# A change to a kernel

A Trainium2 kernel in raw Bass. Each change is traced through the code before it is run; then its result is given, and at the end why.

## The kernel

This version passes the check below. Parts that the changes do not touch are left out, as marked.

~~~python
from contextlib import ExitStack
import concourse.bass as bass
from concourse import mybir
F32 = mybir.dt.float32
F32R = mybir.dt.float32r
ALU = mybir.AluOpType
ACT = mybir.ActivationFunctionType
AX = mybir.AxisListType
P = 128
BANK = 512
EPS = 1e-5
HALF_ROOT = -0.5
E_BASE = 2.718281828459045
def build(nc, x, ctx_in, w_q, w_kv, w_out, gamma, beta, w_g, b_g, w_1, b_1, w_3, b_3, w_2, b_2, out):
    B, S, D = x.shape
    M = ctx_in.shape[1]
    INNER = w_q.shape[1]
    DH = 64
    H = INNER // DH
    PAIRS = H // 2
    E = w_1.shape[0]
    FF = w_1.shape[2]
    FC = FF // P
    T = B * S // P
    TB = S // P
    HM = H * M
    CH = -(-HM // P)
    N = B * S
    SCALE = DH ** -0.5
    assert D == P and TB * P == BANK and E == 8
    ctx = ExitStack()
    with ctx:
        def sb(name, shape, dt=F32):
            return ctx.enter_context(nc.sbuf_tensor(name, shape, dt))
        def sem(name):
            return ctx.enter_context(nc.semaphore(name))
        psum = ctx.enter_context(nc.psum_tensor("psum", [P, 8, BANK], F32))
        ident = sb("ident", [P, P])
# ... lines 39 to 43 left out
        wkv_sb = sb("wkv_sb", [P, 2 * INNER])
        wout_sb = sb("wout_sb", [P, PAIRS, P])
        wg_sb = sb("wg_sb", [P, E])
        bg_sb = sb("bg_sb", [P, E])
        VECS = 2 * E * FC + E + 2
        vec_rows = sb("vec_rows", [VECS, P])
        vecs = sb("vecs", [P, VECS])
        b13T = vecs[:, 0:2 * E * FC].rearrange("p (a n) -> p a n", a=2)
        b2T = vecs[:, 2 * E * FC:2 * E * FC + E]
        gamma_sb = vecs[:, VECS - 2:VECS - 1]
        beta_sb = vecs[:, VECS - 1:VECS]
        ctxT = sb("ctxT", [P, B * M])
        wqT = sb("wqT", [P, PAIRS, P])
        kT = sb("kT", [P, PAIRS, B * M])
        vT = sb("vT", [P, PAIRS, B * M])
        g_hi = sb("g_hi", [P, B, HM], F32R)
        g_lo = sb("g_lo", [P, B, HM], F32R)
        voT = sb("voT", [P, B, HM])
        vo = sb("vo", [P, B, CH, P])
# ... lines 63 to 65 left out
        xn = sb("xn", [P, T, P])
        xnT = sb("xnT", [P, T, P])
        xn_hi = sb("xn_hi", [P, T, P], F32R)
        xn_lo = sb("xn_lo", [P, T, P], F32R)
        NP_ = 4
        prob = sb("prob", [P, NP_, HM])
        probT = sb("probT", [P, 2, CH, P])
        negmax = sb("negmax", [P, T, H])
        rowsum = sb("rowsum", [P, T, H])
        x2 = sb("x2", [P, T, P])
        xf = sb("xf", [P, T, P])
        xfT = sb("xfT", [P, N])
        xf_hi = sb("xf_hi", [P, N], F32R)
        xf_lo = sb("xf_lo", [P, N], F32R)
        lg = sb("lg", [P, TB, E])
        pr = sb("pr", [P, TB, E])
# ... lines 82 to 90 left out
        comb_dram = nc.dram_tensor("comb_scratch", [E, N], F32, kind="Internal")
# ... lines 92 to 96 left out
        HB = 4
# ... lines 98 to 102 left out
        ld = {n: sem("ld_" + n) for n in ("x0", "x1", "ctx", "wq", "wk", "wv", "wout", "router", "vecs")}
# ... lines 104 to 106 left out
        pre_mm = sem("pre_mm")
        pre_act = sem("pre_act")
        pre_dve = sem("pre_dve")
        ln_stat = sem("ln_stat")
        ln_mv = sem("ln_mv")
        ln_pool = sem("ln_pool")
        ln_out = sem("ln_out")
        xn_split = sem("xn_split")
        s_mm = sem("s_mm")
        s_dve = sem("s_dve")
        s_sub = sem("s_sub")
        s_exp = sem("s_exp")
        s_rcp = sem("s_rcp")
        s_norm = sem("s_norm")
        t_used = sem("t_used")
        st_mm = sem("st_mm")
        st_free = sem("st_free")
        pv_mm = sem("pv_mm")
        x2_ok = sem("x2_ok")
        xf_hi_ok = sem("xf_hi_ok")
        xf_lo_ok = sem("xf_lo_ok")
        r_act = sem("r_act")
        r_exp1 = sem("r_exp1")
        r_dve = sem("r_dve")
        r_pr = sem("r_pr")
# ... lines 132 to 152 left out
        PER = BANK // (B * M)
        kv_groups = [range(i, min(i + PER, PAIRS)) for i in range(0, PAIRS, PER)]
        h_groups = [(par, g) for g in kv_groups for par in range(2)]
        def head_cols(a, b, par, g):
            return a[:, b, :].rearrange("p (k two m) -> p two k m", two=2, m=M)[:, par, g.start:g.stop, :]
        def bank_heads(bank, b, g):
            return bank[:, 0:len(g) * B * M].rearrange("p (h b m) -> p h b m", b=B, m=M)[:, :, b, :]
        plan = [("ctxT", 0)] + [("kT", i) for i in range(len(kv_groups))] + [("wqT", i) for i in range(PAIRS // 4)]
        plan += [("g", i) for i in range(len(h_groups))] + [("vT", i) for i in range(len(kv_groups))] + [("vecs", 0)]
        plan += [("voT", i) for i in range(len(h_groups))]
        emptied_by = {"ctxT": "a", "vecs": "a", "wqT": "a", "kT": "a", "vT": "a", "g": "ad", "voT": "a"}
        PB = 8
        def empties(n, who):
            return sum(who in emptied_by[k] for k, _ in plan[:n + 1])
        place = {key: n for n, key in enumerate(plan)}
        ROUTE_AT = {T - 3: "xfT", T - 2: "logits"}
        FIRST_ORDER = [(0, 0), (1, 0), (2, 0), (0, 1), (1, 1), (2, 1), (3, 0), (3, 1)]
        FIRST_DONE = [1 + max(j for j, (c, _) in enumerate(FIRST_ORDER) if c == k) for k in range(FC)]
        LAG_T = 3
        ORDER = [(j // 2, j % 2) for j in range(2 * FC)]
        stage = [("xnT", b) for b in range(B)]
        vo_groups = [(b, range(i, min(i + 4, CH))) for b in range(B) for i in range(0, CH, 4)]
        stage += [("vo", i) for i in range(len(vo_groups))]
        pt_groups = [range(i, min(i + 4, CH)) for i in range(0, CH, 4)]
        for t in range(T):
            stage += [("pT", t, i) for i in range(len(pt_groups))] + [("y", t)]
# ... lines 179 to 181 left out
        slot = {key: n for n, key in enumerate(stage)}
        def stage_bank(key):
            return psum[:, 6 + slot[key] % 2, :]
        def rows(c):
            return min(P, HM - c * P)
        RANKED = 2 + 2 * TB
# ... lines 188 to 202 left out
            def load_expert(e):
                for c in range(FC):
                    cols = slice(c * P, (c + 1) * P)
                    if not isinstance(e, int) or e > 0:
                        sp.wait_ge(w_split, FC * e + (c + 1 - FC))
                    sp.dma_start(w_raw[:, c, 0, :], w_1[bass.ds(e, 1), :, cols].rearrange("a k n -> (a k) n")).then_inc(raw_ok[c], 16)
                    sp.dma_start(w_raw[:, c, 1, :], w_3[bass.ds(e, 1), :, cols].rearrange("a k n -> (a k) n")).then_inc(raw_ok[c], 16)
                    sp.dma_start(w_raw[:, c, 2, :], w_2[bass.ds(e, 1), cols, :].rearrange("a k n -> (a k) n")).then_inc(raw_ok[c], 16)
# ... lines 211 to 227 left out
        def _(pool):
# ... lines 229 to 240 left out
            def rstd_step(tiles):
                n = groups[0]
                groups[0] += 1
                pool.wait_ge(ln_mv, TB * (n + 1))
                pool.tensor_scalar(rstd[:, tiles], mv[:, tiles, 1], EPS, None, ALU.add).then_inc(ln_pool, 1)
                pool.wait_ge(ln_pool, 2 * n + 1)
                pool.tensor_tensor(rstd[:, tiles], rstd[:, tiles], neg_half[:, tiles], ALU.pow).then_inc(ln_pool, 1)
            first, second = slice(0, TB), slice(TB, T)
            for tiles in (first, second, first, second):
                rstd_step(tiles)
            def lo_part(e, c):
                pool.wait_ge(hi_w, FC * e + (c + 1))
                pool.tensor_tensor(w_lo[:, c, :, :], w_raw[:, c, :, :], w_hi[:, c, :, :].bitcast(F32),
                                   ALU.subtract).then_inc(w_split, 1)
            for b in range(B):
                half = slice(b * TB, (b + 1) * TB)
                pool.wait_ge(st_free, slot[("xnT", b)] + 1)
                pool.tensor_scalar(xn_hi[:, half, :], xnT[:, half, :], 1.0, 1.0, ALU.mult, ALU.mult).then_inc(xn_split, 1)
            for c in range(FC):
                lo_part(0, c)
            def add_x(t):
                pool.wait_ge(st_free, slot[("y", t)] + 1)
                pool.tensor_tensor(x2[:, t, :], x_sb[:, t, :], xf[:, t, :], ALU.add).then_inc(x2_ok, 1)
            for t in range(T):
                pool.wait_ge(s_rcp, t + 1)
                pool.tensor_tensor(prob[:, t % NP_, :].rearrange("p (h m) -> p h m", h=H),
                                   prob[:, t % NP_, :].rearrange("p (h m) -> p h m", h=H),
                                   rowsum[:, t, :].rearrange("p (h o) -> p h o", o=1).broadcast_to([P, H, M]),
                                   ALU.mult).then_inc(s_norm, 1)
                if t >= LAG_T:
                    add_x(t - LAG_T)
            add_x(T - LAG_T)
            rstd_step(first)
            for t in range(T - LAG_T + 1, T):
                add_x(t)
                if t == T - 2:
                    pool.wait_ge(st_free, slot[("xfT", 0)] + 1)
                    pool.tensor_scalar(xf_hi[:, 0:BANK], xfT[:, 0:BANK], 1.0, 1.0, ALU.mult, ALU.mult).then_inc(xf_hi_ok, 1)
            rstd_step(second)
            pool.wait_ge(st_free, slot[("xfT", 1)] + 1)
            pool.tensor_scalar(xf_hi[:, BANK:N], xfT[:, BANK:N], 1.0, 1.0, ALU.mult, ALU.mult).then_inc(xf_hi_ok, 1)
            pool.wait_ge(r_pr, 2)
            pool.tensor_tensor(expo[1][:, :, :], euler[:, :, :], expo[1][:, :, :], ALU.pow).then_inc(r_exp1, 1)
            pool.wait_ge(acc_z, 1)
            pool.sem_inc(acc_ok, 2)
            def accumulate(e):
                for b in range(B):
                    pool.wait_ge(y_used, 2 * e + (b + 3))
                    pool.wait_ge(acc_ok, 2 * e + (b + 1))
                    pool.tensor_tensor(acc[:, b, :], acc[:, b, :], y_c[:, b, :], ALU.add).then_inc(acc_ok, 1)
# ... lines 291 to 303 left out
        def _(act):
# ... lines 305 to 307 left out
            for n, (kind, i) in enumerate(plan):
                bank = psum[:, n % PB, :]
                act.wait_ge(pre_mm, n + 1)
                if kind == "ctxT":
                    ins = act.activation(ctxT[:, :], bank[:, 0:B * M], ACT.Copy)
                elif kind == "vecs":
                    ins = act.activation(vecs[:, :], bank[:, 0:VECS], ACT.Copy)
                elif kind == "wqT":
                    ins = act.activation(wqT[:, 4 * i:4 * i + 4, :], bank.rearrange("p (a d) -> p a d", d=P), ACT.Copy)
                elif kind in ("kT", "vT"):
                    g = kv_groups[i]
                    ins = act.activation((kT if kind == "kT" else vT)[:, g.start:g.stop, :],
                                         bank[:, 0:len(g) * B * M].rearrange("p (a m) -> p a m", a=len(g)), ACT.Copy)
                else:
                    par, g = h_groups[i]
                    dst, scale = (g_hi, SCALE) if kind == "g" else (voT, 1.0)
                    for b in range(B):
                        ins = act.activation(head_cols(dst, b, par, g), bank_heads(bank, b, g), ACT.Copy, scale=scale)
                ins.then_inc(pre_act, 1)
            act.wait_ge(pre_act, len(plan))
            for b in range(B):
                act.wait_ge(st_mm, slot[("xnT", b)] + 1)
                act.activation(xnT[:, TB * b:TB * b + TB, :], stage_bank(("xnT", b)).rearrange("p (a d) -> p a d", d=P),
                               ACT.Identity, scale=gamma_sb, bias=beta_sb).then_inc(st_free, 1)
            def logits_of(b):
                return stage_bank(("logits", b))[:, 0:TB * E].rearrange("p (t e) -> p t e", e=E)
            def w_hi_part(e, c, past=None):
                act.wait_ge(raw_ok[c], 48 * e + 48)
                if past is not None:
                    act.wait_ge(g2_ok, HB + past)
                elif not isinstance(e, int) or e > 0:
                    act.wait_ge(g2_ok, HB + 2 * FC * e + (2 * c + 2 - 2 * FC))
                act.activation(w_hi[:, c, :, :], w_raw[:, c, :, :], ACT.Copy).then_inc(hi_w, 1)
            def empty_stage(key, dst, src):
                act.wait_ge(st_mm, slot[key] + 1)
                act.activation(dst, src, ACT.Copy).then_inc(st_free, 1)
            def exps(t):
                act.wait_ge(s_sub, t + 1)
                act.activation(prob[:, t % NP_, :], prob[:, t % NP_, :], ACT.Exp).then_inc(s_exp, 1)
            exps(0)
            for i, (b, g) in enumerate(vo_groups):
                act.wait_ge(st_mm, slot[("vo", i)] + 1)
                full = [c for c in g if rows(c) == P]
                src = stage_bank(("vo", i)).rearrange("p (a d) -> p a d", d=P)
                ins = act.activation(vo[:, b, full[0]:full[-1] + 1, :], src[:, 0:len(full), :], ACT.Copy)
                if len(full) < len(g):
                    c = g[-1]
                    ins = act.activation(vo[0:rows(c), b, c, :], src[0:rows(c), len(full), :], ACT.Copy)
                ins.then_inc(st_free, 1)
            exps(1)
            for c in range(FC):
                w_hi_part(0, c)
            exps(2)
            for t in range(T):
                for i, g in enumerate(pt_groups):
                    if i == len(pt_groups) - 1 and t + LAG_T < T:
                        exps(t + LAG_T)
                    act.wait_ge(st_mm, slot[("pT", t, i)] + 1)
                    if i == 0 and t >= 2:
                        act.wait_ge(st_mm, slot[("y", t - 2)] + 1)
                    full = [c for c in g if rows(c) == P]
                    src = stage_bank(("pT", t, i)).rearrange("p (a d) -> p a d", d=P)
                    ins = act.activation(probT[:, t % 2, full[0]:full[-1] + 1, :], src[:, 0:len(full), :], ACT.Copy)
                    if len(full) < len(g):
                        c = g[-1]
                        ins = act.activation(probT[0:rows(c), t % 2, c, :], src[0:rows(c), len(full), :], ACT.Copy)
                    ins.then_inc(st_free, 1)
                empty_stage(("y", t), xf[:, t, :], stage_bank(("y", t))[:, 0:P])
                if t in ROUTE_AT:
                    if ROUTE_AT[t] == "logits":
                        empty_stage(("logits", 0), lg[:, :, :], logits_of(0))
                        act.wait_ge(r_pr, 1)
                        act.activation(pr[:, :, :], pr[:, :, :], ACT.Exp).then_inc(r_act, 1)
                    else:
                        empty_stage(("xfT", 0), xfT[:, 0:BANK], stage_bank(("xfT", 0)))
            act.preload_act_table(ACT.Silu)
            def experts(e, first, last):
                if not first:
                    hi_part(2 * FC * e - 1, (2 * FC - 1) % HB)
                act.activation(b1_now[:, :], b13T[:, 0, bass.ds(FC * e, FC)], ACT.Copy).then_inc(b1_ok, 1)
                for j, (c, _) in enumerate(FIRST_ORDER if first else ORDER):
                    u = 2 * FC * e + j
                    act.wait_ge(g1a, u + 1)
                    act.wait_ge(gate_ok, u + 1)
                    if j == 0:
                        act.wait_ge(b1_ok, e + 1)
                    act.activation(silu[:, j % 2, :], psum[:, j % 2, :], ACT.Silu,
                                   bias=b1_now[:, c:c + 1]).then_inc(silu_ok, 1)
                    if j > 0:
                        hi_part(u - 1, (j - 1) % HB)
                    if first and j == 1:
                        empty_stage(("xfT", 1), xfT[:, BANK:N], stage_bank(("xfT", 1)))
                    elif first and j == 2:
                        empty_stage(("logits", 1), logit[1][:, :, :], logits_of(1))
                    elif first and j in (4, 6):
                        b = (j - 4) // 2
                        empty_stage(("combT", b), combT[:, b * BANK:(b + 1) * BANK], stage_bank(("combT", b))[0:E, :])
                    if j in (1, 3) and not first:
                        w_hi_part(e, FC // 2 + j // 2)
                    elif j in (5, 7) and not last:
                        w_hi_part(e + 1, j // 2 - FC // 2, past=(FIRST_DONE[j // 2 - FC // 2] if first else None))
            def hi_part(u, slot_h):
                act.wait_ge(gate_ok, u + 3)
                act.wait_ge(g2_ok, u + 1)
                act.activation(h_hi[:, slot_h, :], h[:, slot_h % 2, :], ACT.Copy).then_inc(hhi_ok, 1)
# ... lines 413 to 418 left out
        def _(dve):
            def copy_bank(n, kind, i):
                bank = psum[:, n % PB, :]
                dve.wait_ge(pre_mm, n + 1)
                par, g = h_groups[i]
                dve.wait_ge(pre_act, empties(n, "a"))
                for b in range(B):
                    ins = dve.scalar_tensor_tensor(
                        out=head_cols(g_lo, b, par, g), in0=bank_heads(bank, b, g), scalar=SCALE,
                        in1=head_cols(g_hi, b, par, g).bitcast(F32), op0=ALU.mult, op1=ALU.subtract)
                ins.then_inc(pre_dve, 1)
            stat, normed = [0], [0]
            def ln_stats(src, tiles):
                for t in tiles:
                    dve.bn_stats(stats[:, t, :], src[:, t, :]).then_inc(ln_stat, 1)
                    stat[0] += 1
                for k, t in enumerate(tiles):
                    dve.wait_ge(ln_stat, stat[0] - len(tiles) + k + 1)
                    dve.bn_aggr(mv[:, t, :], stats[:, t, :]).then_inc(ln_mv, 1)
            def ln_apply(n, src, dst, tiles):
                dve.wait_ge(ln_pool, 2 * n + 2)
                for t in tiles:
                    dve.tensor_scalar(dst[:, t, :], src[:, t, :], mv[:, t, 0:1], rstd[:, t:t + 1],
                                      ALU.subtract, ALU.mult).then_inc(ln_out, 1)
# ... lines 443 to 450 left out
            ln_apply(1, x_sb, xn, second)
            dve.wait_ge(ln_out, 2 * TB)
            ln_stats(xn, second)
            ln_apply(2, xn, xn, first)
            ln_apply(3, xn, xn, second)
            for n, (kind, i) in enumerate(plan):
                if kind == "g":
                    copy_bank(n, kind, i)
            for b in range(B):
                half = slice(b * TB, (b + 1) * TB)
                dve.wait_ge(xn_split, b + 1)
                dve.tensor_tensor(xn_lo[:, half, :], xnT[:, half, :], xn_hi[:, half, :].bitcast(F32),
                                  ALU.subtract).then_inc(s_dve, 1)
            def scores(t):
                return psum[:, 3 * (t % 2):3 * (t % 2) + 3, :].rearrange("p a n -> p (a n)")[:, 0:HM].rearrange("p (h m) -> p h m", h=H)
            def heads(t):
                return prob[:, t % NP_, :].rearrange("p (h m) -> p h m", h=H)
            chain = [B]
            def sums(t):
                dve.wait_ge(s_exp, t + 1)
                dve.tensor_reduce(rowsum[:, t, :], heads(t), AX.X, ALU.add).then_inc(s_dve, 1)
                chain[0] += 1
                dve.wait_ge(s_dve, chain[0])
                dve.reciprocal(rowsum[:, t, :], rowsum[:, t, :]).then_inc(s_rcp, 1)
            for t in range(T):
                dve.wait_ge(s_mm, t + 1)
                dve.tensor_reduce(negmax[:, t, :], scores(t), AX.X, ALU.max, negate=True).then_inc(s_dve, 1)
                chain[0] += 1
                dve.wait_ge(s_dve, chain[0])
                if t >= NP_:
                    dve.wait_ge(st_mm, slot[("pT", t - NP_, len(pt_groups) - 1)] + 1)
                dve.tensor_tensor(heads(t), scores(t),
                                  negmax[:, t, :].rearrange("p (h o) -> p h o", o=1).broadcast_to([P, H, M]),
                                  ALU.add).then_inc(s_sub, 1)
                if t >= 1:
                    sums(t - 1)
                if t - LAG_T - 1 >= 0:
                    dve.wait_ge(x2_ok, t - LAG_T)
                    ln_stats(x2, [t - LAG_T - 1])
            sums(T - 1)
            dve.wait_ge(ld["router"], 32)
            dve.wait_ge(const_ok, 4)
            route = [0]
            def link(ins):
                ins.then_inc(r_dve, 1)
                route[0] += 1
                dve.wait_ge(r_dve, route[0])
            def over_e(a):
                return a.rearrange("p (t o) -> p t o", o=1).broadcast_to([P, TB, E])
            def xf_lo_part(b):
                half = slice(b * BANK, (b + 1) * BANK)
                dve.wait_ge(xf_hi_ok, b + 1)
                dve.tensor_tensor(xf_lo[:, half], xfT[:, half], xf_hi[:, half].bitcast(F32), ALU.subtract).then_inc(xf_lo_ok, 1)
            def shift_logits(b):
                lgb = logit[b]
                dve.wait_ge(st_free, slot[("logits", b)] + 1)
                link(dve.tensor_tensor(lgb[:, :, :], lgb[:, :, :],
                                       bg_sb[:, :].rearrange("p (o e) -> p o e", o=1).broadcast_to([P, TB, E]), ALU.add))
                link(dve.tensor_reduce(red[:, :], lgb[:, :, :], AX.X, ALU.max))
                dve.tensor_tensor(expo[b][:, :, :], lgb[:, :, :], over_e(red[:, :]), ALU.subtract).then_inc(r_pr, 1)
            def rank_logits(b):
                lgb = logit[b]
                for t in range(TB):
                    other = lgb[:, t, :].rearrange("p (o e) -> p o e", o=1).broadcast_to([P, E, E])
                    me = lgb[:, t, :].rearrange("p (e o) -> p e o", o=1).broadcast_to([P, E, E])
                    dve.tensor_tensor(cmp_a[:, t * E:(t + 1) * E, :], other, me, ALU.is_gt).then_inc(r_dve, 1)
                    dve.tensor_tensor(cmp_b[:, t * E:(t + 1) * E, :], other, me, ALU.is_equal).then_inc(r_dve, 1)
                    route[0] += 2
                dve.wait_ge(r_dve, route[0])
                low4 = lower[:, :, :].rearrange("p e f -> p (e f)").rearrange("p (o n) -> p o n", o=1).broadcast_to([P, TB, E * E])
                b4 = cmp_b[:, :, :].rearrange("p (t e) f -> p t (e f)", t=TB)
                link(dve.tensor_tensor(b4, b4, low4, ALU.mult))
                link(dve.tensor_tensor(cmp_a[:, :, :], cmp_a[:, :, :], cmp_b[:, :, :], ALU.add))
                link(dve.tensor_reduce(rank[:, :, :].rearrange("p t e -> p (t e)"), cmp_a[:, :, :], AX.X, ALU.add))
                link(dve.tensor_scalar(rank[:, :, :], rank[:, :, :], 2.0, None, ALU.is_lt))
            def combine_weights(b):
                prb = expo[b]
                dve.wait_ge(r_exp1 if b else r_act, 1)
                link(dve.tensor_reduce(red[:, :], prb[:, :, :], AX.X, ALU.add))
                link(dve.reciprocal(red[:, :], red[:, :]))
                link(dve.tensor_tensor(prb[:, :, :], prb[:, :, :], over_e(red[:, :]), ALU.mult))
                link(dve.tensor_tensor(prb[:, :, :], prb[:, :, :], rank[:, :, :], ALU.mult))
                link(dve.tensor_reduce(red[:, :], prb[:, :, :], AX.X, ALU.add))
                link(dve.tensor_scalar(red[:, :], red[:, :], 1e-6, None, ALU.add))
                link(dve.reciprocal(red[:, :], red[:, :]))
                dve.tensor_tensor(comb[:, b * TB:(b + 1) * TB, :], prb[:, :, :], over_e(red[:, :]), ALU.mult).then_inc(comb_ok, 1)
            ln_apply(4, x2, xf, first)
            for t in range(T - LAG_T - 1, T - LAG_T + 1):
                dve.wait_ge(x2_ok, t + 1)
                ln_stats(x2, [t])
            xf_lo_part(0)
            shift_logits(0)
            rank_logits(0)
            combine_weights(0)
            for t in range(T - LAG_T + 1, T):
                dve.wait_ge(x2_ok, t + 1)
                ln_stats(x2, [t])
            dve.sem_inc(gate_ok, 2)
            dve.sem_inc(y_used, 2)
            def lo_part(u, j):
                dve.wait_ge(hhi_ok, u + 1)
                dve.tensor_tensor(h_lo[:, j % HB, :], h[:, j % 2, :], h_hi[:, j % HB, :].bitcast(F32),
                                  ALU.subtract).then_inc(hlo_ok, 1)
            def combine(e, b):
                dve.wait_ge(g2_ok, 2 * FC * e + (HB + 2 * FC - 1 + b))
                dve.wait_ge(acc_ok, 2 * e + (b + 1))
                dve.scalar_tensor_tensor(out=y_c[:, b, :], in0=psum[:, 4 + b, :], scalar=b2T[:, bass.ds(e, 1)],
                                         in1=cb[:, bass.ds(e, 1), b * BANK:(b + 1) * BANK].rearrange("p a n -> p (a n)"),
                                         op0=ALU.add, op1=ALU.mult).then_inc(y_used, 1)
            def gate(e, j, c):
                u = 2 * FC * e + j
                if not isinstance(u, int) or u >= 2:
                    dve.wait_ge(hlo_ok, u - 1)
                dve.wait_ge(g1b, u + 1)
                dve.wait_ge(silu_ok, u + 1)
                dve.scalar_tensor_tensor(out=h[:, j % 2, :], in0=psum[:, 2 + j % 2, :],
                                         scalar=b13T[:, 1, bass.ds(FC * e + c, 1)], in1=silu[:, j % 2, :],
                                         op0=ALU.add, op1=ALU.mult).then_inc(gate_ok, 1)
            def experts(e, first):
                between = {0: lambda: ln_apply(5, x2, xf, second), 1: lambda: xf_lo_part(1), 2: lambda: shift_logits(1),
                           3: lambda: rank_logits(1), 4: lambda: combine_weights(1)} if first else {}
                for j, (c, _) in enumerate(FIRST_ORDER if first else ORDER):
                    gate(e, j, c)
                    if j > 0 or not first:
                        lo_part(2 * FC * e + j - 1, (j - 1) % HB)
                    if j in between:
                        between[j]()
                    if 0 < j <= B and not first:
                        combine(e - 1, j - 1)
# ... lines 580 to 594 left out
        def _(pe):
            def mm3(dst, w_h, w_l, m_h, m_l):
                pe.matmul(dst, w_h, m_h, start=True, stop=False)
                pe.matmul(dst, w_l, m_h, start=False, stop=False)
                return pe.matmul(dst, w_h, m_l, start=False, stop=True)
            pe.wait_ge(ident_ok, 1)
            def open_pre(n):
                if n >= PB:
                    for who, s in (("a", pre_act), ("d", pre_dve)):
                        if who in emptied_by[plan[n - PB][0]]:
                            pe.wait_ge(s, empties(n - PB, who))
                return psum[:, n % PB, :]
            def both_parities(banks, g, done, left, right):
                for k, pair in enumerate(g):
                    for par in range(2):
                        r = slice(DH * par, DH * par + DH)
                        ins = pe.matmul(banks[par][:, k * B * M:(k + 1) * B * M], left[r, pair, :], right[r, pair, :],
                                        start=True, stop=True)
                        if k == len(g) - 1:
                            ins.then_inc(done, 1)
            for n, (kind, i) in enumerate(plan):
                if kind in ("g", "voT"):
                    par, g = h_groups[i]
                    if i == 0 and kind == "g":
                        pe.wait_ge(pre_act, empties(place[("wqT", PAIRS // 4 - 1)], "a"))
                    elif i == 0:
                        pe.wait_ge(ld["wout"], 16)
                        pe.wait_ge(pre_act, empties(place[("vT", len(kv_groups) - 1)], "a"))
                    if par == 0:
                        both_parities([open_pre(n), open_pre(n + 1)], g, pre_mm, *((wqT, kT) if kind == "g" else (wout_sb, vT)))
                    continue
                bank = open_pre(n)
                if kind == "ctxT":
                    pe.wait_ge(ld["ctx"], 16)
                    for b in range(B):
                        ins = pe.transpose(bank[:, b * M:(b + 1) * M], ctx_sb[:, b, :], ident[0:M, 0:M])
# ... lines 631 to 633 left out
                elif kind == "wqT":
                    if i == 0:
                        pe.wait_ge(ld["wq"], 16)
                    for k in range(4):
                        pair = 4 * i + k
                        ins = pe.transpose(bank[:, k * P:(k + 1) * P], wq_sb[:, pair * P:(pair + 1) * P], ident[:, :])
                else:
                    if i == 0:
                        pe.wait_ge(ld["wk" if kind == "kT" else "wv"], 16)
                        pe.wait_ge(pre_act, 1)
                    base = 0 if kind == "kT" else INNER
                    for k, pair in enumerate(kv_groups[i]):
                        ins = pe.matmul(bank[:, k * B * M:(k + 1) * B * M], wkv_sb[:, base + pair * P:base + (pair + 1) * P],
                                        ctxT[:, :], start=True, stop=True)
                ins.then_inc(pre_mm, 1)
            def score_mm(t):
                b = t // TB
                if t % TB == 0:
                    pe.wait_ge(s_dve, b + 1)
                if t >= 2:
                    pe.wait_ge(s_sub, t - 1)
                for k in range(3):
                    cols = slice(k * BANK, min((k + 1) * BANK, HM))
                    ins = mm3(psum[:, 3 * (t % 2) + k, 0:cols.stop - cols.start], xn_hi[:, t, :], xn_lo[:, t, :],
                              g_hi[:, b, cols], g_lo[:, b, cols])
                ins.then_inc(s_mm, 1)
            def open_stage(key):
                if slot[key] >= 2:
                    pe.wait_ge(st_free, slot[key] - 1)
                return stage_bank(key)
            pe.wait_ge(pre_act, empties(len(plan) - 1, "a"))
            pe.wait_ge(pre_dve, empties(len(plan) - 1, "d"))
            for b in range(B):
                bank = open_stage(("xnT", b))
                pe.wait_ge(ln_out, 2 * T - TB + TB * b)
                for k in range(TB):
                    ins = pe.transpose(bank[:, k * P:(k + 1) * P], xn[:, TB * b + k, :], ident[:, :])
                ins.then_inc(st_mm, 1)
            score_mm(0)
            score_mm(1)
            for i, (b, g) in enumerate(vo_groups):
                bank = open_stage(("vo", i))
                for k, c in enumerate(g):
                    ins = pe.transpose(bank[0:rows(c), k * P:(k + 1) * P], voT[:, b, c * P:c * P + rows(c)], ident[:, :])
                ins.then_inc(st_mm, 1)
            score_mm(2)
            def router_mm(kind, b):
                bank = open_stage((kind, b))
                if kind == "xfT":
                    pe.wait_ge(ln_out, 2 * T + TB * (b + 1))
                elif kind == "logits":
                    pe.wait_ge(st_free, slot[("xfT", b)] + 1)
                else:
                    pe.wait_ge(comb_ok, b + 1)
                for k in range(TB):
                    t = TB * b + k
                    if kind == "xfT":
                        ins = pe.transpose(bank[:, k * P:(k + 1) * P], xf[:, t, :], ident[:, :])
                    elif kind == "logits":
                        ins = pe.matmul(bank[:, k * E:(k + 1) * E], xfT[:, t * P:(t + 1) * P], wg_sb[:, :],
                                        start=True, stop=True)
                    else:
                        ins = pe.transpose(bank[0:E, k * P:(k + 1) * P], comb[:, t, :], ident[:, :])
                ins.then_inc(st_mm, 1)
# ... lines 698 to 717 left out
            LAG = 3
            def up(e, j, order=ORDER):
                c, b = order[j]
                u = 2 * FC * e + j
                half = slice(b * BANK, (b + 1) * BANK)
                pe.wait_ge(w_split, FC * e + (c + 1))
                pe.wait_ge(gate_ok, u + 1)
                mm3(psum[:, j % 2, :], w_hi[:, c, 0, :], w_lo[:, c, 0, :], xf_hi[:, half], xf_lo[:, half]).then_inc(g1a, 1)
                mm3(psum[:, 2 + j % 2, :], w_hi[:, c, 1, :], w_lo[:, c, 1, :], xf_hi[:, half], xf_lo[:, half]).then_inc(g1b, 1)
            def down(e, j, order=ORDER):
                c, b = order[j]
                u = 2 * FC * e + j
                pe.wait_ge(hlo_ok, u + 1)
                if c == 0:
                    pe.wait_ge(y_used, 2 * e + (b + 1))
                dst = psum[:, 4 + b, :]
                pe.matmul(dst, w_hi[:, c, 2, :], h_hi[:, j % HB, :], start=(c == 0), stop=False)
                pe.matmul(dst, w_lo[:, c, 2, :], h_hi[:, j % HB, :], start=False, stop=False)
                pe.matmul(dst, w_hi[:, c, 2, :], h_lo[:, j % HB, :], start=False, stop=(c == FC - 1)).then_inc(g2_ok, 1)
            def steady(e):
                for j in range(2 * FC):
                    k = j + LAG
                    up(e + k // (2 * FC), k % (2 * FC)) if k >= 2 * FC else up(e, k)
                    down(e, j)
# ... lines 742 to 765 left out
_INS = ['x', 'ctx_1024', 'L0_xattn_W_q', 'L0_xattn_W_kv', 'L0_xattn_W_out', 'L0_xattn_ln_gamma', 'L0_xattn_ln_beta',
        'L0_ffn_Wg', 'L0_ffn_bg', 'L0_ffn_W1', 'L0_ffn_b1', 'L0_ffn_W3', 'L0_ffn_b3', 'L0_ffn_W2', 'L0_ffn_b2']
_OUTS = [((2, 512, 128), 'float32')]
def kernel(**inputs):
# ... lines 770 to 775 left out
    for name in _INS:
        a = _np.ascontiguousarray(inputs[name])
        arrays[f"in_{name}_dram"] = a
        args.append(nc.dram_tensor(f"in_{name}_dram", a.shape, _mybir.dt.from_np(a.dtype), kind="ExternalInput").ap())
    for i, (shape, dtype) in enumerate(_OUTS):
        dt = _mybir.dt.from_np(_np.dtype(dtype))
        args.append(nc.dram_tensor(f"out_{i}_dram", shape, dt, kind="ExternalOutput").ap())
# ... lines 783 to 787 left out
~~~

## The check

Each version is built for the chip and then run in the instruction-level simulator with its race detector on. The run must end, and the outputs must be finite and agree with the reference within bounds. A version can fail by a data race, a semaphore race, a deadlock, NaN or inf, wrong values, a read of memory that it has not written, or a refusal by the build. The simulator fills memory that was never written with NaN and refuses most reads of bytes that still belong to an earlier tile.

## Change 1, to the kernel above

~~~diff
--- before.py
+++ after.py
@@ -111,17 +111,14 @@
         ln_mv = sem("ln_mv")
         ln_pool = sem("ln_pool")
         ln_out = sem("ln_out")
-        xn_split = sem("xn_split")
         s_mm = sem("s_mm")
         s_dve = sem("s_dve")
         s_sub = sem("s_sub")
         s_exp = sem("s_exp")
         s_rcp = sem("s_rcp")
         s_norm = sem("s_norm")
-        t_used = sem("t_used")
         st_mm = sem("st_mm")
         st_free = sem("st_free")
-        pv_mm = sem("pv_mm")
         x2_ok = sem("x2_ok")
         xf_hi_ok = sem("xf_hi_ok")
         xf_lo_ok = sem("xf_lo_ok")
@@ -158,20 +155,22 @@
         def bank_heads(bank, b, g):
             return bank[:, 0:len(g) * B * M].rearrange("p (h b m) -> p h b m", b=B, m=M)[:, :, b, :]
         plan = [("ctxT", 0)] + [("kT", i) for i in range(len(kv_groups))] + [("wqT", i) for i in range(PAIRS // 4)]
-        plan += [("g", i) for i in range(len(h_groups))] + [("vT", i) for i in range(len(kv_groups))] + [("vecs", 0)]
-        plan += [("voT", i) for i in range(len(h_groups))]
-        emptied_by = {"ctxT": "a", "vecs": "a", "wqT": "a", "kT": "a", "vT": "a", "g": "ad", "voT": "a"}
+        plan += [("vecs", 0)]
+        for i in range(len(h_groups)):
+            plan += [("g", i)] + ([("xnT", i // 2)] if i % 2 and i // 2 < B else [])
+        emptied_by = {"ctxT": "a", "vecs": "a", "wqT": "a", "kT": "a", "g": "ad", "xnT": "a"}
         PB = 8
         def empties(n, who):
             return sum(who in emptied_by[k] for k, _ in plan[:n + 1])
         place = {key: n for n, key in enumerate(plan)}
+        assert len(h_groups) >= 2 * B
         ROUTE_AT = {T - 3: "xfT", T - 2: "logits"}
         FIRST_ORDER = [(0, 0), (1, 0), (2, 0), (0, 1), (1, 1), (2, 1), (3, 0), (3, 1)]
         FIRST_DONE = [1 + max(j for j, (c, _) in enumerate(FIRST_ORDER) if c == k) for k in range(FC)]
         LAG_T = 3
         ORDER = [(j // 2, j % 2) for j in range(2 * FC)]
-        stage = [("xnT", b) for b in range(B)]
         vo_groups = [(b, range(i, min(i + 4, CH))) for b in range(B) for i in range(0, CH, 4)]
+        stage = [("vT", i) for i in range(len(kv_groups))] + [("voT", i) for i in range(len(h_groups))]
         stage += [("vo", i) for i in range(len(vo_groups))]
         pt_groups = [range(i, min(i + 4, CH)) for i in range(0, CH, 4)]
         for t in range(T):
@@ -252,33 +251,24 @@
                 pool.wait_ge(hi_w, FC * e + (c + 1))
                 pool.tensor_tensor(w_lo[:, c, :, :], w_raw[:, c, :, :], w_hi[:, c, :, :].bitcast(F32),
                                    ALU.subtract).then_inc(w_split, 1)
-            for b in range(B):
-                half = slice(b * TB, (b + 1) * TB)
-                pool.wait_ge(st_free, slot[("xnT", b)] + 1)
-                pool.tensor_scalar(xn_hi[:, half, :], xnT[:, half, :], 1.0, 1.0, ALU.mult, ALU.mult).then_inc(xn_split, 1)
-            for c in range(FC):
-                lo_part(0, c)
             def add_x(t):
                 pool.wait_ge(st_free, slot[("y", t)] + 1)
                 pool.tensor_tensor(x2[:, t, :], x_sb[:, t, :], xf[:, t, :], ALU.add).then_inc(x2_ok, 1)
             for t in range(T):
+                if t >= LAG_T:
+                    add_x(t - LAG_T)
+                if t - LAG_T == TB - 1:
+                    rstd_step(first)
                 pool.wait_ge(s_rcp, t + 1)
                 pool.tensor_tensor(prob[:, t % NP_, :].rearrange("p (h m) -> p h m", h=H),
                                    prob[:, t % NP_, :].rearrange("p (h m) -> p h m", h=H),
                                    rowsum[:, t, :].rearrange("p (h o) -> p h o", o=1).broadcast_to([P, H, M]),
                                    ALU.mult).then_inc(s_norm, 1)
-                if t >= LAG_T:
-                    add_x(t - LAG_T)
-            add_x(T - LAG_T)
-            rstd_step(first)
-            for t in range(T - LAG_T + 1, T):
+                if t < FC:
+                    lo_part(0, t)
+            for t in range(T - LAG_T, T):
                 add_x(t)
-                if t == T - 2:
-                    pool.wait_ge(st_free, slot[("xfT", 0)] + 1)
-                    pool.tensor_scalar(xf_hi[:, 0:BANK], xfT[:, 0:BANK], 1.0, 1.0, ALU.mult, ALU.mult).then_inc(xf_hi_ok, 1)
             rstd_step(second)
-            pool.wait_ge(st_free, slot[("xfT", 1)] + 1)
-            pool.tensor_scalar(xf_hi[:, BANK:N], xfT[:, BANK:N], 1.0, 1.0, ALU.mult, ALU.mult).then_inc(xf_hi_ok, 1)
             pool.wait_ge(r_pr, 2)
             pool.tensor_tensor(expo[1][:, :, :], euler[:, :, :], expo[1][:, :, :], ALU.pow).then_inc(r_exp1, 1)
             pool.wait_ge(acc_z, 1)
@@ -314,21 +304,21 @@
                     ins = act.activation(vecs[:, :], bank[:, 0:VECS], ACT.Copy)
                 elif kind == "wqT":
                     ins = act.activation(wqT[:, 4 * i:4 * i + 4, :], bank.rearrange("p (a d) -> p a d", d=P), ACT.Copy)
-                elif kind in ("kT", "vT"):
+                elif kind == "kT":
                     g = kv_groups[i]
-                    ins = act.activation((kT if kind == "kT" else vT)[:, g.start:g.stop, :],
+                    ins = act.activation(kT[:, g.start:g.stop, :],
                                          bank[:, 0:len(g) * B * M].rearrange("p (a m) -> p a m", a=len(g)), ACT.Copy)
+                elif kind == "xnT":
+                    if i == 0:
+                        act.wait_ge(pre_act, place[("vecs", 0)] + 1)
+                    for dst in (xn_hi, xnT):
+                        ins = act.activation(dst[:, TB * i:TB * i + TB, :], bank.rearrange("p (a d) -> p a d", d=P),
+                                             ACT.Identity, scale=gamma_sb, bias=beta_sb)
                 else:
                     par, g = h_groups[i]
-                    dst, scale = (g_hi, SCALE) if kind == "g" else (voT, 1.0)
                     for b in range(B):
-                        ins = act.activation(head_cols(dst, b, par, g), bank_heads(bank, b, g), ACT.Copy, scale=scale)
+                        ins = act.activation(head_cols(g_hi, b, par, g), bank_heads(bank, b, g), ACT.Copy, scale=SCALE)
                 ins.then_inc(pre_act, 1)
-            act.wait_ge(pre_act, len(plan))
-            for b in range(B):
-                act.wait_ge(st_mm, slot[("xnT", b)] + 1)
-                act.activation(xnT[:, TB * b:TB * b + TB, :], stage_bank(("xnT", b)).rearrange("p (a d) -> p a d", d=P),
-                               ACT.Identity, scale=gamma_sb, bias=beta_sb).then_inc(st_free, 1)
             def logits_of(b):
                 return stage_bank(("logits", b))[:, 0:TB * E].rearrange("p (t e) -> p t e", e=E)
             def w_hi_part(e, c, past=None):
@@ -341,45 +331,55 @@
             def empty_stage(key, dst, src):
                 act.wait_ge(st_mm, slot[key] + 1)
                 act.activation(dst, src, ACT.Copy).then_inc(st_free, 1)
+            def empty_xfT(b):
+                half = slice(b * BANK, (b + 1) * BANK)
+                act.wait_ge(st_mm, slot[("xfT", b)] + 1)
+                act.activation(xf_hi[:, half], stage_bank(("xfT", b)), ACT.Copy).then_inc(xf_hi_ok, 1)
+                act.activation(xfT[:, half], stage_bank(("xfT", b)), ACT.Copy).then_inc(st_free, 1)
             def exps(t):
                 act.wait_ge(s_sub, t + 1)
                 act.activation(prob[:, t % NP_, :], prob[:, t % NP_, :], ACT.Exp).then_inc(s_exp, 1)
+            for i, g in enumerate(kv_groups):
+                empty_stage(("vT", i), vT[:, g.start:g.stop, :],
+                            stage_bank(("vT", i))[:, 0:len(g) * B * M].rearrange("p (a m) -> p a m", a=len(g)))
             exps(0)
+            for i, (par, g) in enumerate(h_groups):
+                act.wait_ge(st_mm, slot[("voT", i)] + 1)
+                for b in range(B):
+                    ins = act.activation(head_cols(voT, b, par, g), bank_heads(stage_bank(("voT", i)), b, g), ACT.Copy)
+                ins.then_inc(st_free, 1)
+            exps(1)
+            def empty_chunks(key, g, dst):
+                full = [c for c in g if rows(c) == P]
+                src = stage_bank(key).rearrange("p (a d) -> p a d", d=P)
+                ins = act.activation(dst[:, full[0]:full[-1] + 1, :], src[:, 0:len(full), :], ACT.Copy)
+                if len(full) < len(g):
+                    c = g[-1]
+                    ins = act.activation(dst[0:rows(c), c, :], src[0:rows(c), len(full), :], ACT.Copy)
+                ins.then_inc(st_free, 1)
             for i, (b, g) in enumerate(vo_groups):
                 act.wait_ge(st_mm, slot[("vo", i)] + 1)
-                full = [c for c in g if rows(c) == P]
-                src = stage_bank(("vo", i)).rearrange("p (a d) -> p a d", d=P)
-                ins = act.activation(vo[:, b, full[0]:full[-1] + 1, :], src[:, 0:len(full), :], ACT.Copy)
-                if len(full) < len(g):
-                    c = g[-1]
-                    ins = act.activation(vo[0:rows(c), b, c, :], src[0:rows(c), len(full), :], ACT.Copy)
-                ins.then_inc(st_free, 1)
-            exps(1)
-            for c in range(FC):
-                w_hi_part(0, c)
+                empty_chunks(("vo", i), g, vo[:, b])
             exps(2)
             for t in range(T):
                 for i, g in enumerate(pt_groups):
-                    if i == len(pt_groups) - 1 and t + LAG_T < T:
-                        exps(t + LAG_T)
                     act.wait_ge(st_mm, slot[("pT", t, i)] + 1)
                     if i == 0 and t >= 2:
                         act.wait_ge(st_mm, slot[("y", t - 2)] + 1)
-                    full = [c for c in g if rows(c) == P]
-                    src = stage_bank(("pT", t, i)).rearrange("p (a d) -> p a d", d=P)
-                    ins = act.activation(probT[:, t % 2, full[0]:full[-1] + 1, :], src[:, 0:len(full), :], ACT.Copy)
-                    if len(full) < len(g):
-                        c = g[-1]
-                        ins = act.activation(probT[0:rows(c), t % 2, c, :], src[0:rows(c), len(full), :], ACT.Copy)
-                    ins.then_inc(st_free, 1)
+                    empty_chunks(("pT", t, i), g, probT[:, t % 2])
+                if t == T - 1:
+                    act.wait_ge(r_pr, 1)
+                    act.activation(pr[:, :, :], pr[:, :, :], ACT.Exp).then_inc(r_act, 1)
                 empty_stage(("y", t), xf[:, t, :], stage_bank(("y", t))[:, 0:P])
+                if t + LAG_T < T:
+                    exps(t + LAG_T)
+                if t < FC:
+                    w_hi_part(0, t)
                 if t in ROUTE_AT:
                     if ROUTE_AT[t] == "logits":
                         empty_stage(("logits", 0), lg[:, :, :], logits_of(0))
-                        act.wait_ge(r_pr, 1)
-                        act.activation(pr[:, :, :], pr[:, :, :], ACT.Exp).then_inc(r_act, 1)
                     else:
-                        empty_stage(("xfT", 0), xfT[:, 0:BANK], stage_bank(("xfT", 0)))
+                        empty_xfT(0)
             act.preload_act_table(ACT.Silu)
             def experts(e, first, last):
                 if not first:
@@ -396,7 +396,7 @@
                     if j > 0:
                         hi_part(u - 1, (j - 1) % HB)
                     if first and j == 1:
-                        empty_stage(("xfT", 1), xfT[:, BANK:N], stage_bank(("xfT", 1)))
+                        empty_xfT(1)
                     elif first and j == 2:
                         empty_stage(("logits", 1), logit[1][:, :, :], logits_of(1))
                     elif first and j in (4, 6):
@@ -456,11 +456,11 @@
             for n, (kind, i) in enumerate(plan):
                 if kind == "g":
                     copy_bank(n, kind, i)
-            for b in range(B):
-                half = slice(b * TB, (b + 1) * TB)
-                dve.wait_ge(xn_split, b + 1)
-                dve.tensor_tensor(xn_lo[:, half, :], xnT[:, half, :], xn_hi[:, half, :].bitcast(F32),
-                                  ALU.subtract).then_inc(s_dve, 1)
+                elif kind == "xnT":
+                    half = slice(i * TB, (i + 1) * TB)
+                    dve.wait_ge(pre_act, empties(n, "a"))
+                    dve.tensor_tensor(xn_lo[:, half, :], xnT[:, half, :], xn_hi[:, half, :].bitcast(F32),
+                                      ALU.subtract).then_inc(s_dve, 1)
             def scores(t):
                 return psum[:, 3 * (t % 2):3 * (t % 2) + 3, :].rearrange("p a n -> p (a n)")[:, 0:HM].rearrange("p (h m) -> p h m", h=H)
             def heads(t):
@@ -482,11 +482,12 @@
                 dve.tensor_tensor(heads(t), scores(t),
                                   negmax[:, t, :].rearrange("p (h o) -> p h o", o=1).broadcast_to([P, H, M]),
                                   ALU.add).then_inc(s_sub, 1)
-                if t >= 1:
-                    sums(t - 1)
                 if t - LAG_T - 1 >= 0:
                     dve.wait_ge(x2_ok, t - LAG_T)
                     ln_stats(x2, [t - LAG_T - 1])
+                if t >= 1:
+                    sums(t - 1)
+            ln_apply(4, x2, xf, first)
             sums(T - 1)
             dve.wait_ge(ld["router"], 32)
             dve.wait_ge(const_ok, 4)
@@ -500,6 +501,7 @@
             def xf_lo_part(b):
                 half = slice(b * BANK, (b + 1) * BANK)
                 dve.wait_ge(xf_hi_ok, b + 1)
+                dve.wait_ge(st_free, slot[("xfT", b)] + 1)
                 dve.tensor_tensor(xf_lo[:, half], xfT[:, half], xf_hi[:, half].bitcast(F32), ALU.subtract).then_inc(xf_lo_ok, 1)
             def shift_logits(b):
                 lgb = logit[b]
@@ -534,17 +536,17 @@
                 link(dve.tensor_scalar(red[:, :], red[:, :], 1e-6, None, ALU.add))
                 link(dve.reciprocal(red[:, :], red[:, :]))
                 dve.tensor_tensor(comb[:, b * TB:(b + 1) * TB, :], prb[:, :, :], over_e(red[:, :]), ALU.mult).then_inc(comb_ok, 1)
-            ln_apply(4, x2, xf, first)
-            for t in range(T - LAG_T - 1, T - LAG_T + 1):
+            def late_stats(t):
                 dve.wait_ge(x2_ok, t + 1)
                 ln_stats(x2, [t])
+            late_stats(T - 4)
             xf_lo_part(0)
+            late_stats(T - 3)
             shift_logits(0)
             rank_logits(0)
+            late_stats(T - 2)
             combine_weights(0)
-            for t in range(T - LAG_T + 1, T):
-                dve.wait_ge(x2_ok, t + 1)
-                ln_stats(x2, [t])
+            late_stats(T - 1)
             dve.sem_inc(gate_ok, 2)
             dve.sem_inc(y_used, 2)
             def lo_part(u, j):
@@ -613,15 +615,12 @@
                         if k == len(g) - 1:
                             ins.then_inc(done, 1)
             for n, (kind, i) in enumerate(plan):
-                if kind in ("g", "voT"):
+                if kind == "g":
                     par, g = h_groups[i]
-                    if i == 0 and kind == "g":
+                    if i == 0:
                         pe.wait_ge(pre_act, empties(place[("wqT", PAIRS // 4 - 1)], "a"))
-                    elif i == 0:
-                        pe.wait_ge(ld["wout"], 16)
-                        pe.wait_ge(pre_act, empties(place[("vT", len(kv_groups) - 1)], "a"))
                     if par == 0:
-                        both_parities([open_pre(n), open_pre(n + 1)], g, pre_mm, *((wqT, kT) if kind == "g" else (wout_sb, vT)))
+                        both_parities([open_pre(n), open_pre(n + 1)], g, pre_mm, wqT, kT)
                     continue
                 bank = open_pre(n)
                 if kind == "ctxT":
@@ -637,13 +636,16 @@
                     for k in range(4):
                         pair = 4 * i + k
                         ins = pe.transpose(bank[:, k * P:(k + 1) * P], wq_sb[:, pair * P:(pair + 1) * P], ident[:, :])
+                elif kind == "xnT":
+                    pe.wait_ge(ln_out, 2 * T - TB + TB * i)
+                    for k in range(TB):
+                        ins = pe.transpose(bank[:, k * P:(k + 1) * P], xn[:, TB * i + k, :], ident[:, :])
                 else:
                     if i == 0:
-                        pe.wait_ge(ld["wk" if kind == "kT" else "wv"], 16)
+                        pe.wait_ge(ld["wk"], 16)
                         pe.wait_ge(pre_act, 1)
-                    base = 0 if kind == "kT" else INNER
                     for k, pair in enumerate(kv_groups[i]):
-                        ins = pe.matmul(bank[:, k * B * M:(k + 1) * B * M], wkv_sb[:, base + pair * P:base + (pair + 1) * P],
+                        ins = pe.matmul(bank[:, k * B * M:(k + 1) * B * M], wkv_sb[:, pair * P:(pair + 1) * P],
                                         ctxT[:, :], start=True, stop=True)
                 ins.then_inc(pre_mm, 1)
             def score_mm(t):
@@ -663,20 +665,28 @@
                 return stage_bank(key)
             pe.wait_ge(pre_act, empties(len(plan) - 1, "a"))
             pe.wait_ge(pre_dve, empties(len(plan) - 1, "d"))
-            for b in range(B):
-                bank = open_stage(("xnT", b))
-                pe.wait_ge(ln_out, 2 * T - TB + TB * b)
-                for k in range(TB):
-                    ins = pe.transpose(bank[:, k * P:(k + 1) * P], xn[:, TB * b + k, :], ident[:, :])
-                ins.then_inc(st_mm, 1)
             score_mm(0)
             score_mm(1)
+            pe.wait_ge(ld["wv"], 16)
+            for i, g in enumerate(kv_groups):
+                bank = open_stage(("vT", i))
+                for k, pair in enumerate(g):
+                    ins = pe.matmul(bank[:, k * B * M:(k + 1) * B * M],
+                                    wkv_sb[:, INNER + pair * P:INNER + (pair + 1) * P], ctxT[:, :], start=True, stop=True)
+                ins.then_inc(st_mm, 1)
+            pe.wait_ge(ld["wout"], 16)
+            for i, (par, g) in enumerate(h_groups):
+                if par == 0:
+                    pe.wait_ge(st_free, slot[("vT", i // 2)] + 1)
+                    both_parities([open_stage(("voT", i)), open_stage(("voT", i + 1))], g, st_mm, wout_sb, vT)
+            score_mm(2)
             for i, (b, g) in enumerate(vo_groups):
+                if i == 0:
+                    pe.wait_ge(st_free, slot[("voT", len(h_groups) - 1)] + 1)
                 bank = open_stage(("vo", i))
                 for k, c in enumerate(g):
                     ins = pe.transpose(bank[0:rows(c), k * P:(k + 1) * P], voT[:, b, c * P:c * P + rows(c)], ident[:, :])
                 ins.then_inc(st_mm, 1)
-            score_mm(2)
             def router_mm(kind, b):
                 bank = open_stage((kind, b))
                 if kind == "xfT":
~~~

### Trace

1. Hunks in order.
- Semaphores `xn_split`, `t_used`, `pv_mm` are dropped.
- `plan` loses vT and voT, moves `vecs` forward and interleaves `("xnT", b)` among the g entries. `stage` now begins with vT and voT.
- Pool: the xn_hi block and the four `lo_part(0, c)` calls leave. `add_x` moves ahead of the norm in each trip, `rstd_step(first)` moves inside the loop, `lo_part(0, t)` follows the norm, and both xf_hi writes leave.
- ACT: the plan loop writes xn_hi and xnT. vT, voT, `empty_xfT` and `empty_chunks` are added. `exps(t + LAG_T)` moves after the y copy, `w_hi_part(0, t)` follows it, and the r_pr exp moves to trip T-1.
- DVE: xn_lo moves inside the plan loop. `ln_stats(x2, ...)` moves before `sums(t - 1)`. `ln_apply(4)` moves before `sums(T - 1)`. `xf_lo_part` gains a st_free wait, and the late stats are spread out.
- PE: xnT goes into plan banks; vT and voT go into stage banks 6 and 7; `score_mm(2)` stands before vo.

2. Sizes. The output is (2, 512, 128), so B=2, N=1024, T=8, TB=4. `FIRST_ORDER` names chunks 0..3, and `FIRST_DONE` needs every chunk of `range(FC)` to occur there; the order has 2·FC=8 entries, so FC=4. M and PAIRS are not printed as constants. A split with three kv groups (M=77, PAIRS=8) is used below only as a worked example.

3. Plan slots. Example: ctxT 0, kT 1-3, wqT 4-5, vecs 6, g0 7, g1 8, xnT0 9, g2 10, g3 11, xnT1 12, g4 13, g5 14. Is `open_pre(n + 1)` still the odd parity's bank? xnT is inserted only after odd i, so g pairs stay adjacent: 7/8, 10/11, 13/14. The xnT entries use banks 1 and 4, after `pe.wait_ge(pre_act, empties(n - PB, "a"))`, values 2 and 5, which cover kT0 in bank 1 and wqT0 in bank 4.

4. Is xn_hi ordered before its readers? ACT writes xn_hi, then xnT, and only the second increments pre_act. The Trainium skill's PSUM page describes ScalarE's queue as strict FIFO, and an engine-attached update fires on completion. DVE waits `empties(n, "a")` (10 for xnT0), and PE waits for all pre_act before `score_mm(0)`. The gamma and beta reads are preceded by `act.wait_ge(pre_act, place[("vecs", 0)] + 1)`, value 7. Rounding ACT output into F32R from PSUM is the same operand kind as g_hi's write. DVE's xn_lo makes s_dve 1 and 2, matching `chain = [B]` and `pe.wait_ge(s_dve, b + 1)`.

5. Stage slots in the example: vT 0-2, voT 3-8, vo 9-14. voT0/1 open slots 3 and 4, waiting st_free 2 and 3, so every vT they read has been copied. Slot 9 is preceded by `pe.wait_ge(st_free, slot[("voT", len(h_groups) - 1)] + 1)`, value 9. Bank 6 or 7 is first reused by a stage slot after the full pre_act and pre_dve waits. These banks are ordered.

6. Start of the softmax. ACT empties vT, then `exps(0)` waits s_sub 1, which DVE trip 0 gives after s_mm 1. voT emptying and `exps(1)` follow. `score_mm(2)` needs s_sub 1, and s_sub 3 lets `exps(2)` run. DVE's `sums(0)` and `sums(1)` need s_exp 1 and 2. None of these waits on a later item.

7. Does the new `lo_part(0, t)` in Pool's loop fit with the moved ACT and DVE waits? Among the waits per trip are:
- Pool trip t: `add_x(t - 3)` if t>=3; `s_rcp >= t+1`; norm; then `pool.wait_ge(hi_w, t + 1)` if t<4.
- ACT trip t: pT copies, y copy, `exps(t + 3)` waiting `s_sub >= t+4`, then `w_hi_part(0, t)`, which increments hi_w.
- DVE trip t: scores, subtract (s_sub becomes t+1), then if t>=4 `dve.wait_ge(x2_ok, t - LAG_T)`, then `sums(t - 1)`.
The PE loop over pT and y (lines 698 to 717) is left out; the steps below need nothing from it.

8. Trip 0: Pool norms tile 0 and waits hi_w 1. ACT needs s_sub 4, from DVE trip 3, which has no x2_ok wait. Nothing in these lines blocks it. Trip 1: Pool waits hi_w 2. ACT needs s_sub 5, from DVE trip 4's subtract, which stands before that trip's x2_ok wait. That is also satisfiable.

9. Trip 2, by hand:
- Pool finishes norm(2) and waits at `pool.wait_ge(hi_w, FC * e + (c + 1))`, value 3.
- The third hi_w increment is ACT's `w_hi_part(0, 2)`. Ahead of it on ACT stands `exps(5)`, since 2+3<8, with `act.wait_ge(s_sub, t + 1)`, value 6.
- The sixth s_sub increment is DVE trip 5's subtract. DVE must first leave trip 4, where `dve.wait_ge(x2_ok, t - LAG_T)` asks for 1.
- The first x2_ok increment is `add_x(0)`. Pool reaches it only at trip t=3 by `if t >= LAG_T: add_x(t - LAG_T)`, after trip 2's `lo_part(0, 2)`.
So Pool waits on ACT, ACT on DVE, and DVE on Pool.

10. Could another increment break the ring? The printed hi_w increment is only in `w_hi_part`, whose earlier calls give 1 and 2; the former up-front loop over c is deleted. The printed x2_ok increment is only in `add_x`, and the printed s_sub increment only in the DVE loop, once per trip. Each engine stream is in order, so no later instruction can overtake its wait. Data already available, such as y(0), does not help, because Pool has not reached the instruction that uses it.

11. The old order, for comparison. The four `w_hi_part` calls stood before ACT's tile loop, and all four `lo_part(0, c)` before Pool's. The ring's hi_w edge is new. Moving `ln_stats` before `sums` does not create it: the x2_ok wait precedes trip 5's subtract in either order.

12. Remaining places. `xf_lo_part` waits both xf_hi_ok and st_free, so xfT and xf_hi are covered. ACT's exp of `pr` waits r_pr 1 in trip T-1; its copy of y(7) follows, while DVE's `late_stats(T - 2)` needs only x2 tile 6. These come after the stall.

13. Weighing. The prologue's new accesses are ordered by pre_act, st_free and s_dve, with no earlier race seen in the printed lines. The ring of step 9 depends on no timing: with T=8, LAG_T=3 and FC=4 it closes on every schedule, with Pool at hi_w 3, ACT at s_sub 6 and DVE at x2_ok 1. The forecast is a deadlock midway through attention, before any output.

Verdict before the run: it deadlocks (chance of passing: 3 in 100).

### Result

The version deadlocked.

~~~text
DeadlockException: Deadlock detected!
simulate(): machine quiescent with 24 timeline(s) still parked — deadlock:
  core 0 I-1570: parked on SemWait { wait: SyncWait { sync_type: semaphore, id: 124, ant_name: Some("s_norm"), wait_mode: sem_ge_imm, wait_value: Some(4), wait_reg: None }, receive_overhead_ns: 12 }
  core 0 I-217: parked on SemWait { wait: SyncWait { sync_type: semaphore, id: 142, ant_name: Some("hi_w"), wait_mode: sem_ge_imm, wait_value: Some(3), wait_reg: None }, receive_overhead_ns: 35 }
  core 0 I-450: parked on SemWait { wait: SyncWait { sync_type: semaphore, id: 121, ant_name: Some("s_sub"), wait_mode: sem_ge_imm, wait_value: Some(6), wait_reg: None }, receive_overhead_ns: 8 }
[cut]
~~~

## Trying a fix

Step 9 found this ring. The message shows Pool's `hi_w` wait at 3 and ACT's `s_sub` wait at 6; DVE's `x2_ok` wait is not in the uncut part. `w_hi_part(0, t)` must stand before `exps(t + LAG_T)`, which keeps the interleaving.

~~~diff
--- before.py
+++ after.py
@@ -372,8 +372,8 @@
                     act.activation(pr[:, :, :], pr[:, :, :], ACT.Exp).then_inc(r_act, 1)
                 empty_stage(("y", t), xf[:, t, :], stage_bank(("y", t))[:, 0:P])
+                if t < FC:
+                    w_hi_part(0, t)
                 if t + LAG_T < T:
                     exps(t + LAG_T)
-                if t < FC:
-                    w_hi_part(0, t)
                 if t in ROUTE_AT:
                     if ROUTE_AT[t] == "logits":
~~~

In trip 2 the third `hi_w` increment now needs only y(2), which rests on norm(2), already issued. Pool then reaches `add_x(0)` and DVE leaves trip 4. Trip 3 closes likewise: `hi_w` 4 needs y(3), not `s_sub` 7. No count or buffer changes. `rstd_step(first)` in Pool trip 6 gets `ln_mv` 20 from DVE trip 7 before `sums(6)`. The left-out PE loop and a race after the former stall remain the risk. Chance of passing: 87 in 100.

The patched version passed the check.

The run confirms that the swap opens the ring; the patched version was not run on a chip. It cures the fault and keeps the interleaving, but `exps(t + LAG_T)` now stands behind `raw_ok[c]` in trips 0 to 3. "needs only y(2)" is false: `raw_ok[2]` and `exps(4)` (`s_sub` 5) count too. That y(2) rests on norm(2) is a guess at left-out lines. "must stand before" is too strong: by the printed lines, Pool could instead run `lo_part(0, 2)` after `add_x(0)` and norm(3), and `lo_part(0, 3)` after `add_x(1)` and norm(4) (not run).

## Why change 1 failed

The rule comes from the code: a wait must not stand ahead, on its own stream, of the increment that it depends on, directly or through other engines. Before the change, all `w_hi_part(0, c)` and `lo_part(0, c)` calls stood before the tile loops. The Trainium skill's page on debugging hangs lists an unsatisfiable set of semaphore waits as a cause, so a chip would hang too (not run).

The trace in hindsight. The trace's forecast was right. Step 9 decided it by following each awaited value to the one instruction that supplies it. Step 10 rests in part on left-out lines, since it searched only the printed increments; the result agrees with it. Steps 3 and 5 use an example split for M and PAIRS, which the printed code does not fix. Step 7's remark that the steps below need nothing from the left-out PE loop holds for the ring of step 9, but not for step 8: `s_sub` 4 and 5 need the score matmuls of tiles 3 and 4, which only that loop can issue. The message bears step 8 out, since Pool had passed `hi_w` 2 and ACT `s_sub` 5. The deadlock does not test all of steps 3 to 5, but the patched version keeps those prologue accesses, and the simulator accepted them.

To carry over. When work that waits on another engine is moved into a software-pipelined loop, follow the awaited increment back through every wait ahead of it on each stream, trip by trip, and check that none needs something the waiting engine issues after that wait, in the same trip or a later one.
